# A change to a kernel

A Trainium2 kernel in Tile for eight cores. Each change is traced through the code before it is run; then its result is given, and at the end why.

## The reference

~~~python
import numpy as np
import jax
import jax.numpy as jnp
def _softmax(x, axis=-1):
    return jax.nn.softmax(x, axis=axis)
def _gelu(x):
    return jax.nn.gelu(x, approximate=True)
def _silu(x):
    return jax.nn.silu(x)
def _sigmoid(x):
    return jax.nn.sigmoid(x)
def _layernorm(x, axis=-1, eps=1e-05):
    m = jnp.mean(x, axis=axis, keepdims=True)
    v = jnp.var(x, axis=axis, keepdims=True)
    return (x - m) / jnp.sqrt(v + eps)
def _scatter_add(tgt, idx, src, axis=0):
    return tgt.at[idx].add(src)
def _segment_sum(src, seg, n):
    return jax.ops.segment_sum(src, seg, n)
kernel_name = 'mk_adj_preln_d1_adj_r2_0ad647'
def setup_float32(seed: int=0):
    np.random.seed(seed)
    _w = jnp.asarray
    def _rec_inputs():
        import jax
        import jax.numpy as jnp
        _gk = jax.random.key(0)
        x = 7.22e-05 + 1 * jax.random.normal(jax.random.fold_in(_gk, 1), (64, 128, 1024), jnp.float32)
        _a = jax.random.bernoulli(jax.random.fold_in(_gk, 2), 0.0625, (128, 128))
        _a = jnp.logical_or(_a, jnp.swapaxes(_a, -1, -2))
        _a = jnp.logical_or(_a, jnp.eye(128, dtype=bool))
        _af = _a.astype(jnp.float32)
        _af = _af * jax.random.uniform(jax.random.fold_in(_gk, 3), (128, 128), jnp.float32, 0.05, 0.27663)
        adj = _af
        return (x, adj)
    x, adj = _rec_inputs()
    def _L0_gnn_setup():
        import jax, jax.numpy as jnp
        import numpy as np
        N, B, T = (1024, 16, 128)
        key = jax.random.key(0)
        k1, k2, k3, k4 = jax.random.split(key, 4)
        x = jax.random.normal(k1, (B, T, N), dtype=jnp.float32)
        weight = jax.random.normal(k2, (T, T), dtype=jnp.float32) * (1.0 / np.sqrt(T))
        bias = jax.random.normal(k3, (T,), dtype=jnp.float32) * 0.01
        u = jax.random.uniform(k4, (N * N, 2), dtype=jnp.float32, minval=1e-06, maxval=1.0 - 1e-06)
        gumbel = -jnp.log(-jnp.log(u))
        return {'x': x, 'weight': weight, 'bias': bias, 'gumbel': gumbel}
    _L0_gnn_all = _L0_gnn_setup()
    _L0_gnn_in = {k: v for k, v in _L0_gnn_all.items() if k in ('bias', 'gumbel')}
    del _L0_gnn_all
    return {'x': x, 'adj': adj, 'L0_gnn_bias': _L0_gnn_in['bias'], 'L0_gnn_gumbel': _L0_gnn_in['gumbel']}
def reference_float32(x, adj, L0_gnn_bias, L0_gnn_gumbel):
    import jax
    import jax.numpy as jnp
    def _L0_gnn_ref(x, weight, bias, gumbel):
        import jax, jax.numpy as jnp
        import numpy as np
        N, B, T = (1024, 16, 128)
        xp = jnp.transpose(x, (2, 0, 1))
        n = xp.shape[0]
        xs = jax.lax.stop_gradient(xp)
        x_avg = xs.mean(axis=1)
        x_norm = x_avg / jnp.maximum(jnp.linalg.norm(x_avg, axis=-1, keepdims=True), 1e-12)
        sim = (x_norm @ x_norm.T + 1.0) * 0.5
        sim_flat = sim.reshape(-1)
        score0 = sim_flat + gumbel[:, 0]
        score1 = 1.0 - sim_flat + gumbel[:, 1]
        adj = (score0 > score1).astype(xp.dtype).reshape(n, n)
        adj_sym = jnp.clip(adj + adj.T, 0.0, 1.0)
        nmask = jnp.clip(adj_sym + jnp.eye(n, dtype=xp.dtype), 0.0, 1.0)
        common = nmask @ nmask.T
        max_common = common.max()
        valid = adj_sym * (common > 1.0).astype(xp.dtype) > 0
        struct = jnp.where(valid, common / max_common * common, 0.0)
        W = adj * struct
        deg = W.sum(axis=0)
        dinv = jnp.where(deg > 0, deg ** (-0.5), 0.0)
        Wn = dinv[:, None] * W * dinv[None, :]
        xw = jnp.einsum('nbt,to->nbo', xp, weight)
        out = jnp.einsum('sd,sbt->dbt', Wn, xw) + bias
        return jnp.transpose(out, (1, 2, 0))
    h = jnp.maximum(_layernorm(x, axis=-1), 0.0)
    x = x + _L0_gnn_ref(h, adj, L0_gnn_bias, L0_gnn_gumbel)
    return x
_drawn_inputs = setup_float32
def setup_float32(seed=0):
    import zlib
    import numpy as np
    out = dict(_drawn_inputs(seed))
    spreads = {}
    factors = {'L0_gnn_bias': 8.0, 'L0_gnn_gumbel': 12.466}
    for name, (base, spread) in spreads.items():
        noise = np.random.default_rng([zlib.crc32(name.encode()), seed]).standard_normal(out[name].shape)
        drawn = base * np.exp(spread * noise) if base else spread * noise
        out[name] = jnp.asarray(drawn.astype(out[name].dtype))
    for name, factor in factors.items():
        out[name] = (out[name] * factor).astype(out[name].dtype)
    return out
def setup_inputs():
    return {k: jnp.asarray(v).astype(jnp.bfloat16) for k, v in setup_float32(0).items()}
def reference(**inputs):
    out = reference_float32(**{k: v.astype(jnp.float32) for k, v in inputs.items()})
    return jax.tree.map(lambda v: v.astype(jnp.bfloat16), out)
~~~

## The kernel

This version passes the check below.

~~~python
import numpy as np
import concourse.bass as bass
from concourse import mybir
from concourse.libnrt import get_dma_mask_from_physical, logical_to_physical_core_id, PhysicalAddress
GROUPS = [list(range(8))]
ACT = mybir.ActivationFunctionType
ALU = mybir.AluOpType
ET = mybir.EngineType
BF = mybir.dt.bfloat16
F32 = mybir.dt.float32
FP16 = mybir.dt.float16
PACK = 2048.0
ROUND = 1.5 * 2.0 ** 23
EPS = 1e-5
LN_SCALE = float(2.0 ** 40)
def input_shard_spec():
    return {}
def _core(arm, r):
    return PhysicalAddress.from_phys(logical_to_physical_core_id(arm.logical - arm.logical % 8 + r))
def _engines(mask):
    return bin(mask).count("1")
def _after(tc, inst, dep):
    tc.add_manual_dep(inst.ins, dep.ins.name,
                      mybir.DependencyInfo(mybir.DependencyClass.Sync, mybir.DependencyReason.DATA), reason="order")
def kernel(tc, ins, outs):
    nc = tc.nc
    x, adj, bias, gum = ins["x"], ins["adj"], ins["L0_gnn_bias"], ins["L0_gnn_gumbel"]
    out = outs[0]
    V, S, G, T = nc.vector, nc.scalar, nc.gpsimd, nc.tensor
    ptab = np.arange(128)
    consts = np.zeros((128, 128 + 16 + 8), np.float32)
    consts[:, :128] = np.eye(128)
    consts[ptab, 128 + ptab % 16] = 1.0
    consts[ptab, 144 + ptab // 16] = 1.0
    ctab = nc.inline_tensor(consts)
    pid_s = nc.sync.partition_id()
    gview = gum[:, :].rearrange("(h r e j) two -> h r e (j two)", h=2, r=8, e=64, j=1024)
    def gather(cc, pieces, between=None):
        for arm in tc.SwitchCoreId([ET.Pool], n=128):
            rank = arm.logical % 8
            to = _core(arm, 0)
            if rank != 0:
                mask = get_dma_mask_from_physical(arm.pa.phys, to.phys)
                for i, (src, dst, sem) in enumerate(pieces):
                    if between and i == 6:
                        between()
                    cc.remote_dma(dst[:, rank - 1, :], src, remote_sem=sem,
                                  pid=to.pnc, routing_id=to.rid, dma_engine_mask=mask)
            else:
                cc.wait_entry_barrier(synchronizes=[])
                if between:
                    between()
                n = sum(_engines(get_dma_mask_from_physical(_core(arm, r).phys, arm.pa.phys)) for r in range(1, 8))
                for src, dst, sem in pieces:
                    cc.wait_inc(sem, n, acquire=[dst])
            if between:
                cc.wait_inc(cc.sems[19], nc.gpsimd.remote_dma_broadcast_local_sem_inc, acquire_for_writing=[wps[2][:]],
                            block_collective=True)
    keep = tc.alloc_tile_pool(name="keep", bufs=1)
    ps = tc.alloc_tile_pool(name="ps", bufs=1, space=bass.MemoryType.PSUM)
    xb = keep.tile([128, 8, 1024], BF, name="xb")
    xw = keep.tile([128, 8, 1024], BF, name="xw")
    y = [[None if h == 0 and b < 2 else keep.tile([128, 512], BF, name=f"y{h}_{b}") for b in range(8)] for h in range(2)]
    wall0 = keep.tile([128, 2, 8, 256], BF, name="wall0")
    wall1 = keep.tile([128, 8, 512], BF, name="wall1")
    wps = [keep.tile([128, n, 64], BF, name=f"wp{k}") for k, n in enumerate((4, 4, 8))]
    hb = keep.tile([128, 8, 1024], BF, name="hb")
    wt = keep.tile([128, 128], BF, name="wt")
    wb = keep.tile([128, 8, 128], BF, name="wb")
    w = keep.tile([128, 8, 128], BF, name="w")
    ones = keep.tile([128, 128], BF, name="ones")
    fill = keep.tile([128, 512], BF, name="fill")
    sto = keep.tile([128, 8, 2], F32, name="sto")
    tiny = keep.tile([128, 1], F32, name="tiny")
    lg = keep.tile([128, 129], F32, name="lg")
    dgr = keep.tile([128, 129], F32, name="dgr")
    dinv_all = keep.tile([128, 8], F32, name="dinv_all")
    dcols = keep.tile([128, 8, 1], F32, name="dcols")
    dcn = keep.tile([128, 1], F32, name="dcn")
    bias_f = keep.tile([128, 1], F32, name="bias_f")
    yq = [[keep.tile([128, 256], BF, name=f"yq{b}{k}") for k in range(2)] for b in range(2)]
    bank = lambda n=512: ps.tile([128, n], F32, tag="bank", bufs=7, name="bank")
    pair = lambda: [bank(), bank()]
    with tc.sbuf_pool(name="early", bufs=1) as early:
        mm = early.tile([128, 1024], BF, name="mm")
        c2 = early.tile([128, 1024], BF, name="c2")
        c1 = early.tile([128, 512], FP16, name="c1")
        minus = early.tile([128, 128], FP16, name="minus")
        bcol = early.tile([128, 1], BF, name="bcol")
        xt = early.tile([128, 8, 1024], BF, name="xt")
        ct = early.tile([128, 152], F32, name="ct")
        grow = early.tile([128, 1024, 2], BF, name="grow")
        gcol = early.tile([128, 2, 8, 64, 2], BF, name="gcol")
        xa = early.tile([128, 1024], BF, name="xa")
        sta = early.tile([128, 64, 2], F32, name="sta")
        xs = [early.tile([128, 2, 8, 64], FP16, name=f"nma{k}") for k in range(4)]
        junk = ps.tile([128, 512], F32, tag="junk", bufs=1, name="junk")
        S.preload_act_table_set("natural_log_exp_and_others")
        gv2 = gum[:, :].rearrange("(c p h r e) two -> h r p c (e two)", c=8, p=128, h=2, r=8, e=64)
        for arm in tc.SwitchCoreId([ET.SP], n=128):
            r = arm.logical % 8
            for bo in range(8):
                nc.sync.dma_start(out=xt[:, bo, :], in_=x[8 * bo:8 * bo + 8, 16 * r:16 * r + 16, :])
                if bo == 3:
                    nc.sync.dma_start(out=ct[:], in_=ctab[:, :])
            for h in range(2):
                nc.sync.dma_start(out=grow[64 * h:64 * h + 64, :, :],
                                  in_=gview[h, r, :, :].rearrange("e (j two) -> e j two", two=2))
            for h in range(2):
                nc.sync.dma_start(out=gcol[:, h, :, :, :].rearrange("p c e two -> p c (e two)"), in_=gv2[h, r, :, :, :])
            nc.sync.dma_start(out=wt[:], in_=adj[:, :])
            nc.sync.dma_start(out=bcol[:], in_=bias.rearrange("(p a) -> p a", a=1))
        xbl = [nc.sync.dma_start(out=xb[:, 2 * q:2 * q + 2, :],
                                 in_=x[bass.ds(pid_s * 8 + 2 * q, 2), :, :].rearrange("b t n -> t b n"))
               for q in range(4)]
        ident = ct[:, 0:128]
        sel = ct[:, 128:144]
        msk = ct[:, 144:152]
        G.memset(ones[:], 1.0)
        G.memset(fill[:], 1.0)
        epsc = early.tile([128, 1], F32, name="epsc")
        G.memset(epsc[:], EPS)
        lnb = early.tile([128, 2], F32, name="lnb")
        G.memset(lnb[:, 0:1], float(0.5 * np.log(LN_SCALE)))
        G.memset(lnb[:, 1:2], float(-0.5 * np.log(LN_SCALE)))
        G.memset(tiny[:], 1e-18)
        floor = early.tile([128, 1], F32, name="floor")
        G.memset(floor[:], LN_SCALE * 1e-32)
        sel64 = early.tile([128, 16], F32, name="sel64")
        negi = early.tile([128, 1, 128], F32, name="negi")
        with tc.collective(replica_groups=GROUPS, sems=24,
                           shared_outs=[xa[:], sta[:], *[t[:] for t in xs], dcols[:], wall0[:]]) as cc, \
                tc.manual_schedule(engines={ET.PE, ET.Activation, ET.DVE, ET.Pool}):
            def busy(n, rhs):
                for _ in range(n):
                    T.matmul(junk[:], lhsT=ones[:], rhs=rhs, start=True, stop=True)
            nmr = early.tile([128, 8, 2], F32, name="nmr")
            var = early.tile([128, 8], F32, name="var")
            lnv = early.tile([128, 8], F32, name="lnv")
            selr = early.tile([128, 8, 16], BF, name="selr")
            drow = early.tile([128, 1024], F32, name="drow")
            dcol = early.tile([128, 8, 128], F32, name="dcol")
            dmin = early.tile([128, 8, 128], F32, name="dmin")
            pav = pair()
            hs = {}
            def total(bo):
                scv = early.tile([128, 1024], BF, name="scv", bufs=2)
                V.tensor_scalar(out=scv[:], in0=xt[:, bo, :], scalar1=-1.0 / 1024, scalar2=0.0,
                                op0=ALU.mult, op1=ALU.add, accum_out=nmr[:, bo, 0:1])
                scr = early.tile([128, 1024], BF, name="scr", bufs=2)
                S.activation(scr[:], xt[:, bo, :], ACT.Square, bias=nmr[:, bo, 0:1], accum_out=var[:, bo:bo + 1])
            def total_shifted(bo):
                x0 = xt[:, bo, 0:1]
                scr = early.tile([128, 1024], BF, name="scr", bufs=2)
                raw = early.tile([128, 2], F32, name="raw", bufs=2)
                S.activation(scr[:], xt[:, bo, :], ACT.Square, scale=-1.0, bias=x0, accum_out=raw[:, 0:1])
                scv = early.tile([128, 1024], BF, name="scv", bufs=2)
                V.tensor_scalar(out=scv[:], in0=xt[:, bo, :], scalar1=-1.0 / 1024, scalar2=0.0,
                                op0=ALU.mult, op1=ALU.add, accum_out=nmr[:, bo, 0:1])
                off = early.tile([128, 2], F32, name="off", bufs=2)
                G.tensor_tensor(out=off[:, 0:1], in0=nmr[:, bo, 0:1], in1=x0, op=ALU.add)
                G.tensor_tensor(out=off[:, 1:2], in0=off[:, 0:1], in1=off[:, 0:1], op=ALU.mult)
                G.tensor_scalar(out=var[:, bo:bo + 1], in0=off[:, 1:2], scalar1=-1024.0, scalar2=raw[:, 0:1], op0=ALU.mult, op1=ALU.add)
            def relu(bo, E=V):
                hs[bo] = early.tile([128, 1024], BF, name="h0", bufs=8)
                E.tensor_scalar(out=hs[bo][:], in0=xt[:, bo, :], scalar1=nmr[:, bo, 0:1], scalar2=0.0,
                                op0=ALU.add, op1=ALU.max)
            def rstd(a, z):
                S.activation(lnv[:, a:z], var[:, a:z], ACT.Ln, scale=1.0 / 1024, bias=epsc[:])
                S.activation(nmr[:, a:z, 1], lnv[:, a:z], ACT.Exp, scale=-0.5)
            def select(bo, E):
                if E is S:
                    S.mul(selr[:, bo, :], sel64[:], nmr[:, bo, 1:2])
                else:
                    E.tensor_scalar(out=selr[:, bo, :], in0=sel64[:], scalar1=nmr[:, bo, 1:2], scalar2=1.0,
                                    op0=ALU.mult, op1=ALU.mult)
            def average(bo):
                for q in range(2):
                    T.matmul(pav[q][0:16, :], lhsT=selr[:, bo, :],
                             rhs=hs[bo][:, 512 * q:512 * q + 512],
                             start=(bo == 0), stop=(bo == 7))
            def stats(bo):
                st6 = early.tile([128, 2, 6], F32, name="st6", bufs=2)
                for q in range(2):
                    V.bn_stats(out=st6[:, q, :], in_=xt[:, bo, 512 * q:512 * q + 512])
                ag = early.tile([128, 2], F32, name="ag", bufs=2)
                V.bn_aggr(out=ag[:], in_=st6[:].rearrange("p a b -> p (a b)"))
                V.tensor_scalar(out=nmr[:, bo, 0:1], in0=ag[:, 0:1], scalar1=-1.0, scalar2=None, op0=ALU.mult)
                V.tensor_scalar(out=var[:, bo:bo + 1], in0=ag[:, 1:2], scalar1=1024.0, scalar2=None, op0=ALU.mult)
            busy(8, fill[:])
            pid_v = nc.vector.partition_id()
            total_shifted(0)
            total_shifted(1)
            G.tensor_scalar(out=sel64[:], in0=sel, scalar1=1.0 / 64, scalar2=1.0, op0=ALU.mult, op1=ALU.mult)
            G.tensor_scalar(out=negi[:, 0, :], in0=ident, scalar1=-1e30, scalar2=1.0, op0=ALU.mult, op1=ALU.mult)
            G.tensor_scalar(out=minus[:], in0=ident, scalar1=1.0 / PACK - 1.0, scalar2=1.0, op0=ALU.mult, op1=ALU.mult)
            relu(0)
            busy(2, hs[0][:, 0:512])
            total(2)
            relu(1)
            busy(3, hs[1][:, 0:512])
            total(3)
            relu(2)
            busy(2, hs[2][:, 0:512])
            rstd(0, 4)
            total(4)
            relu(3)
            for bo in range(4):
                select(bo, G)
                average(bo)
            total(5)
            relu(4)
            rstd(4, 6)
            total(6)
            relu(5)
            stats(7)
            busy(1, fill[:])
            for bo in (4, 5):
                select(bo, V)
                average(bo)
            relu(6)
            relu(7)
            rstd(6, 8)
            for bo in (6, 7):
                select(bo, V)
                average(bo)
            for q in range(4):
                sl = slice(256 * q, 256 * q + 256)
                G.tensor_tensor(out=drow[:, sl], in0=grow[:, sl, 1], in1=grow[:, sl, 0], op=ALU.subtract)
            def thresholds(E, q, n):
                E.tensor_tensor(out=dcol[:, q:q + n].rearrange("p c (h e) -> p h c e", h=2), in0=gcol[:, :, q:q + n, :, 1],
                                in1=gcol[:, :, q:q + n, :, 0], op=ALU.subtract)
            for q in range(4):
                thresholds(G, q, 1)
            dro = drow[:].rearrange("p (h r e) -> p h r e", h=2, r=8)[:, :, bass.ds(pid_v, 1), :]
            V.tensor_tensor(out=dro, in0=dro, in1=negi[:].rearrange("p a (h e) -> p h a e", h=2), op=ALU.add)
            thresholds(V, 4, 2)
            thresholds(V, 6, 2)
            dT = pair()
            for c in range(8):
                T.transpose(out=dT[c // 4][:, 128 * (c % 4):128 * (c % 4) + 128], in_=drow[:, 128 * c:128 * c + 128], identity=ident)
            pay = early.tile([16, 1024], BF, name="pay")
            V.tensor_copy(out=pay[:, 0:512], in_=pav[0][0:16, :])
            evac = S.copy(pay[:, 512:1024], pav[1][0:16, :])
            for q in (1, 2):
                _after(tc, xbl[q], evac)
            inc = cc.remote_dma_broadcast_einops(xa[:], pay[:], remote_sem=cc.sems[0], repeat="R p f -> S (R p) f")
            cc.wait_inc(cc.sems[0], inc, acquire=[xa[:]])
            dTv = [t[:].rearrange("p (c d) -> p c d", c=4) for t in dT]
            strhs = early.tile([128, 8, 8, 2], F32, name="strhs")
            for k in range(2):
                V.tensor_tensor(out=strhs[:, :, :, k], in0=nmr[:, :, k].unsqueeze(2).to_broadcast([128, 8, 8]),
                                in1=msk.unsqueeze(1).to_broadcast([128, 8, 8]), op=ALU.mult)
            pst = bank(128)
            T.matmul(pst[0:16, :], lhsT=sel, rhs=strhs[:].rearrange("p a b c -> p (a b c)"), start=True, stop=True)
            pays = early.tile([16, 64, 2], F32, name="pays")
            S.copy(pays[:].rearrange("p a b -> p (a b)"), pst[0:16, :])
            inc = cc.remote_dma_broadcast_einops(sta[:], pays[:], remote_sem=cc.sems[1], repeat="R p b k -> S (R p) b k")
            cc.wait_inc(cc.sems[1], inc, acquire=[sta[:]])
            def minimum(c, n):
                V.tensor_tensor(out=dmin[:, c:c + n], in0=dTv[c // 4][:, c % 4:c % 4 + n], in1=dcol[:, c:c + n], op=ALU.min)
            minimum(0, 4)
            busy(3, fill[:])
            xo = early.tile([128, 128], BF, name="xo")
            own = xa[:].rearrange("p (h r e) -> p h r e", h=2, r=8)[:, :, bass.ds(pid_v, 1), :]
            view = lambda t: t[:].rearrange("p (h a e) -> p h a e", h=2, a=1)
            sqo = early.tile([128, 128], BF, name="sqo")
            V.tensor_tensor(out=view(sqo), in0=own, in1=own, op=ALU.mult)
            sq = early.tile([128, 1024], BF, name="sq")
            xah = [slice(0, 512), slice(512, 1024)]
            V.tensor_tensor(out=sq[:, xah[0]], in0=xa[:, xah[0]], in1=xa[:, xah[0]], op=ALU.mult)
            V.tensor_copy(out=view(xo), in_=own)
            V.tensor_tensor(out=sq[:, xah[1]], in0=xa[:, xah[1]], in1=xa[:, xah[1]], op=ALU.mult)
            pn, pnc = bank(128), [bank(4), bank(4)]
            T.matmul(pn[:], lhsT=ones[:], rhs=sqo[:], start=True, stop=True)
            rn = early.tile([128, 8], F32, name="rn")
            nj = early.tile([128, 128], F32, name="nj")
            S.activation(nj[:], pn[:], ACT.Ln, scale=LN_SCALE, bias=floor[:])
            def squares(h):
                for c in range(4):
                    T.matmul(pnc[h][:, c:c + 1], lhsT=sq[:, 512 * h + 128 * c:512 * h + 128 * c + 128], rhs=ones[:, 0:1],
                             start=True, stop=True)
            def inverse(h):
                r = rn[:, 4 * h:4 * h + 4]
                V.tensor_scalar(out=r, in0=pnc[h][:], scalar1=1e-24, scalar2=None, op0=ALU.max)
                S.activation(r, r, ACT.Ln, scale=LN_SCALE)
                S.activation(r, r, ACT.Exp, scale=-0.5, bias=lnb[:, 0:1])
            squares(0)
            squares(1)
            busy(2, fill[:])
            S.activation(nj[:], nj[:], ACT.Exp, scale=-0.5, bias=lnb[:, 0:1])
            inverse(0)
            xd = early.tile([128, 128], BF, name="xd")
            minimum(4, 2)
            V.scalar_tensor_tensor(out=xd[:], in0=nj[:], scalar=1e12, in1=xo[:], op0=ALU.min, op1=ALU.mult)
            inverse(1)
            minimum(6, 2)
            pc = [bank(256), bank(384), bank(384)]
            pcc = lambda c: pc[(c + 1) // 3][:, 128 * max(c if c < 2 else (c - 2) % 3, 0):][:, 0:128]
            nm = early.tile([128, 8, 128], FP16, name="nm")
            nms = early.tile([128, 8, 128], FP16, name="nms")
            pk = early.tile([128, 8, 64], FP16, name="pk")
            am = early.tile([128, 8, 128], BF, name="am")
            for c in range(8):
                T.matmul(pcc(c), lhsT=xa[:, 128 * c:128 * c + 128], rhs=xd[:], start=True, stop=True)
            def hidden_s(b):
                S.activation(hb[:, b, :], xb[:, b, :], ACT.Relu, bias=sto[:, b, 0:1])
            def mask(c):
                V.scalar_tensor_tensor(out=nm[:, c, :], in0=pcc(c), scalar=rn[:, c:c + 1],
                                       in1=dmin[:, c, :], op0=ALU.mult, op1=ALU.is_gt)
            def send(k):
                cs = slice(2 * k, 2 * k + 2)
                V.scalar_tensor_tensor(out=pk[:, cs, :], in0=nm[:, cs, 0:64], scalar=PACK - 1,
                                       in1=nm[:, cs, 64:128], op0=ALU.mult, op1=ALU.add)
                inc = cc.remote_dma_broadcast_einops(xs[k][:], pk[:, cs, :], remote_sem=cc.sems[2 + k], repeat="R p c f -> S p c R f")
                cc.wait_inc(cc.sems[2 + k], inc, acquire=[xs[k][:]])
                S.mul(nms[:, cs, :], nm[:, cs, :], 1.0 / PACK)
            mask(0)
            mask(1)
            mask(2)
            send(0)
            mask(3)
            mask(4)
            send(1)
            V.tensor_copy(out=sto[:], in_=sta[:, bass.ds(pid_v * 8, 8), :])
            hidden_s(0)
            mask(5)
            mask(6)
            send(2)
            mask(7)
            send(3)
            hidden_s(1)
            busy(9, fill[:])
            amf = am[:].rearrange("p c d -> p (c d)")
            wf = w[:].rearrange("p c d -> p (c d)")
            for b in range(8):
                lastw = G.tensor_scalar(out=wb[:, b, :], in0=wt[:], scalar1=sto[:, b, 1:2], scalar2=1.0,
                                        op0=ALU.mult, op1=ALU.mult)
            tc.hold_ready_signals(GROUPS, lastw.ins, stream="land")
            def hidden(b):
                V.tensor_scalar(out=hb[:, b, :], in0=xb[:, b, :], scalar1=sto[:, b, 0:1], scalar2=0.0, op0=ALU.add, op1=ALU.max)
            hidden_s(2)
            G.tensor_copy(out=bias_f[:], in_=bcol[:])
            for c in range(8):
                i = V.scalar_tensor_tensor(out=am[:, c, :], in0=pcc(c), scalar=rn[:, c:c + 1],
                                           in1=dcol[:, c, :], op0=ALU.mult, op1=ALU.is_gt)
                if c == 3:
                    _after(tc, xbl[3], i)
            pcm, pch = bank(), bank()
            def hw(b):
                px = pair()
                for c in range(8):
                    T.matmul(px[c // 4][:, 128 * (c % 4):128 * (c % 4) + 128], lhsT=hb[:, b, 128 * c:128 * c + 128], rhs=wb[:, b, :], start=True, stop=True)
                return px
            def hw_out(b, px):
                for q in range(2):
                    S.copy(xw[:, 4 * q:4 * q + 4, 128 * b:128 * b + 128], px[q][:].rearrange("p (c o) -> p c o", c=4))
            def common(k, p):
                for c in range(2):
                    for q in range(4):
                        T.matmul(p[:, 128 * q:128 * q + 128], lhsT=xs[k][:, c, 2 * q:2 * q + 2, :].rearrange("p r e -> p (r e)"),
                                 rhs=nms[:, 2 * k + c, :], start=(k == 0 and c == 0 and q == 0), stop=(p is pcm and k == 3 and c == 1 and q == 3))
            common(0, pcm)
            common(0, pch)
            for k in (1, 2, 3):
                common(k, pcm)
            for k in (1, 2, 3):
                common(k, pch)
            lo, hi = slice(0, 512), slice(512, 1024)
            V.tensor_scalar(out=c1[:], in0=pcm[:], scalar1=ROUND, scalar2=ROUND, op0=ALU.add, op1=ALU.subtract)
            T.matmul(pch[:], lhsT=minus[:], rhs=c1[:], start=False, stop=True)
            px0 = hw(0)
            S.square(c2[:, lo], c1[:])
            S.activation(c2[:, hi], pch[:], ACT.Square, scale=PACK)
            V.scalar_tensor_tensor(out=mm[:, lo], in0=c1[:], scalar=1.0, in1=amf[:, lo], op0=ALU.is_gt, op1=ALU.mult)
            V.tensor_tensor(out=wf[:, lo], in0=mm[:, lo], in1=c2[:, lo], op=ALU.mult)
            V.scalar_tensor_tensor(out=mm[:, hi], in0=pch[:], scalar=1.5 / PACK, in1=amf[:, hi], op0=ALU.is_gt, op1=ALU.mult)
            V.tensor_tensor(out=wf[:, hi], in0=mm[:, hi], in1=c2[:, hi], op=ALU.mult)
            pdg = bank(129)
            hw_out(0, px0)
            px1 = hw(1)
            busy(1, fill[:])
            for c in range(8):
                T.matmul(pdg[:, 0:128], lhsT=ones[:], rhs=w[:, c, :], start=(c == 0), stop=False)
                T.matmul(pdg[:, 128:129], lhsT=w[:, c, :], rhs=ones[:, 0:1], start=False, stop=(c == 7))
            S.activation(lg[:], pdg[:], ACT.Ln, bias=tiny[:])
            S.activation(dgr[:], lg[:], ACT.Exp, scale=-0.5)
            for b in (3, 4, 5):
                hidden(b)
            V.scalar_tensor_tensor(out=dcn[:], in0=pdg[:, 128:129], scalar=0.0, in1=dgr[:, 128:129], op0=ALU.is_gt, op1=ALU.mult)
            inc = cc.remote_dma_broadcast_einops(dcols[:], dcn[:], remote_sem=cc.sems[23], repeat="R p h -> S p R h")
            cc.wait_inc(cc.sems[23], inc, acquire=[dcols[:]])
            def wnorm(k, c0, c1, e0):
                V.tensor_tensor(out=wps[k][:], in0=w[:, c0:c1, e0:e0 + 64],
                                in1=dgr[:, e0:e0 + 64].unsqueeze(1).to_broadcast([128, c1 - c0, 64]), op=ALU.mult)
            def weights(k):
                wnorm(k, 4 * k, 4 * k + 4, 0)
                inc = cc.remote_dma_broadcast_einops(wall0[:, k], wps[k][:].rearrange("p c e -> p (c e)"),
                                                     remote_sem=cc.sems[21 + k], repeat="R p f -> S p R f")
                cc.wait_inc(cc.sems[21 + k], inc, acquire=[wall0[:, k]])
            weights(0)
            weights(1)
            w0 = wall0[:].rearrange("p k d (c e) -> p k c d e", c=4)
            w1 = wall1[:].rearrange("p d (c e) -> p c d e", c=8)
            def scale(b, cs=range(8)):
                for c in cs:
                    V.tensor_scalar(out=xw[:, c, 128 * b:128 * b + 128], in0=xw[:, c, 128 * b:128 * b + 128],
                                    scalar1=dinv_all[:, c:c + 1], scalar2=None, op0=ALU.mult)
            def scale_s(b):
                for c in range(8):
                    S.mul(xw[:, c, 128 * b:128 * b + 128], xw[:, c, 128 * b:128 * b + 128], dinv_all[:, c:c + 1])
            def first(b, po0, p0, cs):
                for c in cs:
                    for q in p0:
                        last = T.matmul(po0[q][:], lhsT=xw[:, c, 128 * b:128 * b + 128], rhs=w0[:, c // 4, c % 4, 4 * q:4 * q + 4],
                                 start=(c == 0), stop=(c == 7))
                return last
            def halves(b, po0):
                for q in range(2):
                    V.scalar_tensor_tensor(out=yq[b][q][:], in0=po0[q][:], scalar=bias_f[:], in1=xb[:, b, 256 * q:256 * q + 256],
                                           op0=ALU.add, op1=ALU.add)
            hw_out(1, px1)
            for b in (2, 3):
                hw_out(b, hw(b))
            for half in range(2):
                for h in range(2):
                    V.tensor_copy(out=dinv_all[64 * half:64 * half + 64, 4 * h:4 * h + 4],
                                  in_=dcols[64 * h:64 * h + 64].rearrange("p (q two) a -> p two (q a)", two=2)[:, half, :])
            scale(0)
            wnorm(2, 0, 8, 64)
            scale(1)
            busy(4, fill[:])
            hw_out(4, hw(4))
            po0, po1 = [bank(256), bank(256)], [bank(256), bank(256)]
            first(0, po0, (0, 1), range(4))
            busy(1, fill[:])
            first(0, po0, (0,), range(4, 8))
            first(0, po0, (1,), range(4, 8))
            first(1, po1, (0,), range(8))
            lastp = first(1, po1, (1,), range(8))
            halves(0, po0)
            scale(2)
            halves(1, po1)
            hidden(6)
            hidden(7)
            scale_s(3)
    with tc.sbuf_pool(name="landp", bufs=1) as lp:
        pieces = [(h, b) for h in range(2) for b in range(8)][2:]
        land = {p: lp.tile([128, 7, 512], BF, name="land%d_%d" % p) for p in [(0, 0), (0, 1)] + pieces}
        with tc.collective(replica_groups=GROUPS, sems=20, stream="land",
                           shared_outs=[wall1[:], *[t[:] for t in land.values()]]) as cc:
            def product(h, b):
                po = bank()
                for c in range(8):
                    i = T.matmul(po[:], lhsT=xw[:, c, 128 * b:128 * b + 128],
                                 rhs=w1[:, c] if h else w0[:, c // 4, c % 4], start=(c == 0), stop=(c == 7))
                    if c == 0 and h == 0:
                        tc.add_manual_dep(i.ins, lastp.ins.name, mybir.DependencyInfo(
                            mybir.DependencyClass.NoSync, mybir.DependencyReason.DATA), reason="order")
                V.scalar_tensor_tensor(out=y[h][b][:], in0=po[:], scalar=bias_f[:],
                                       in1=xb[:, b, 512 * h:512 * h + 512], op0=ALU.add, op1=ALU.add)
            sent = [(yq[b][q][:], land[0, b][:, :, 256 * q:256 * q + 256], cc.sems[14 + 2 * b + q]) for b in range(2) for q in range(2)]
            sent += [(y[h][b][:], land[h, b][:], cc.sems[i]) for i, (h, b) in enumerate(pieces)]
            with tc.manual_schedule(engines={ET.PE, ET.Activation, ET.DVE}):
                for b in range(2, 8):
                    product(0, b)
                    if b in (3, 4, 5):
                        hw_out(b + 2, hw(b + 2))
                    if 2 <= b < 6:
                        scale(b + 2)
            def second_half():
                cc.remote_dma_broadcast_einops(wall1[:], wps[2][:].rearrange("p c e -> p (c e)"),
                                               remote_sem=cc.sems[18], local_sem=cc.sems[19], repeat="R p f -> S p R f")
            gather(cc, sent[:10], second_half)
            cc.wait_inc(cc.sems[18], 16, acquire=[wall1[:]])
            with tc.manual_schedule(engines={ET.PE, ET.Activation, ET.DVE}):
                for b in range(8):
                    product(1, b)
            gather(cc, sent[10:])
        ov = out.rearrange("(r b) o n -> b o r n", b=8)
        for arm in tc.SwitchCoreId([ET.SP], n=128):
            if arm.logical % 8 == 0:
                def own(h, b):
                    nc.sync.dma_start(out=out[b, :, 512 * h:512 * h + 512], in_=y[h][b][:])
                def rest(h, b, a=0, z=512):
                    nc.sync.dma_start(out=ov[b, :, 1:8, 512 * h + a:512 * h + z], in_=land[h, b][:, :, a:z])
                def own_q(b, q):
                    nc.sync.dma_start(out=out[b, :, 256 * q:256 * q + 256], in_=yq[b][q][:])
                own_q(0, 0)
                own_q(0, 1)
                rest(0, 0, 0, 256)
                own_q(1, 0)
                own_q(1, 1)
                rest(0, 0, 256, 512)
                own(0, 2)
                rest(0, 1, 0, 256)
                rest(0, 1, 256, 512)
                for i, p in enumerate(pieces):
                    if i + 1 < len(pieces):
                        own(*pieces[i + 1])
                    rest(*p)
    ps.release()
    keep.release()
~~~

## The check

Each version is built for the chip and then run in the instruction-level simulator with its race detector on. The run must end, and the outputs must be finite and agree with the reference within bounds. A version can fail by a data race, a semaphore race, a deadlock, NaN or inf, wrong values, a read of memory that it has not written, or a refusal by the build. The simulator fills memory that was never written with NaN and refuses most reads of bytes that still belong to an earlier tile. Tile gives a tile its slot at its first write; tiles of one tag take their slots in the order in which the code first writes them, while other ready work may be reordered; a deadlock over slots is found when the kernel is built.

## Change 1, to the kernel above

~~~diff
--- before.py
+++ after.py
@@ -54,7 +54,7 @@
                 for src, dst, sem in pieces:
                     cc.wait_inc(sem, n, acquire=[dst])
             if between:
-                cc.wait_inc(cc.sems[19], nc.gpsimd.remote_dma_broadcast_local_sem_inc, acquire_for_writing=[wps[2][:]],
+                cc.wait_inc(cc.sems[19], nc.gpsimd.remote_dma_broadcast_local_sem_inc, acquire_for_writing=[w[:]],
                             block_collective=True)
     keep = tc.alloc_tile_pool(name="keep", bufs=1)
     ps = tc.alloc_tile_pool(name="ps", bufs=1, space=bass.MemoryType.PSUM)
@@ -63,7 +63,11 @@
     y = [[None if h == 0 and b < 2 else keep.tile([128, 512], BF, name=f"y{h}_{b}") for b in range(8)] for h in range(2)]
     wall0 = keep.tile([128, 2, 8, 256], BF, name="wall0")
     wall1 = keep.tile([128, 8, 512], BF, name="wall1")
-    wps = [keep.tile([128, n, 64], BF, name=f"wp{k}") for k, n in enumerate((4, 4, 8))]
+    dd = keep.tile([128, 1024], F32, name="dd")
+    drow2 = keep.tile([2, 2, 8, 64], BF, name="drow2")
+    hi2 = keep.tile([2, 128], BF, name="hi2")
+    pay2 = keep.tile([2, 128], BF, name="pay2")
+    negm = keep.tile([128, 1], F32, name="negm")
     hb = keep.tile([128, 8, 1024], BF, name="hb")
     wt = keep.tile([128, 128], BF, name="wt")
     wb = keep.tile([128, 8, 128], BF, name="wb")
@@ -128,8 +132,8 @@
         G.memset(floor[:], LN_SCALE * 1e-32)
         sel64 = early.tile([128, 16], F32, name="sel64")
         negi = early.tile([128, 1, 128], F32, name="negi")
-        with tc.collective(replica_groups=GROUPS, sems=24,
-                           shared_outs=[xa[:], sta[:], *[t[:] for t in xs], dcols[:], wall0[:]]) as cc, \
+        with tc.collective(replica_groups=GROUPS, sems=25,
+                           shared_outs=[xa[:], sta[:], *[t[:] for t in xs], dcols[:], drow2[:], wall0[:]]) as cc, \
                 tc.manual_schedule(engines={ET.PE, ET.Activation, ET.DVE, ET.Pool}):
             def busy(n, rhs):
                 for _ in range(n):
@@ -193,10 +197,11 @@
             total_shifted(1)
             G.tensor_scalar(out=sel64[:], in0=sel, scalar1=1.0 / 64, scalar2=1.0, op0=ALU.mult, op1=ALU.mult)
             G.tensor_scalar(out=negi[:, 0, :], in0=ident, scalar1=-1e30, scalar2=1.0, op0=ALU.mult, op1=ALU.mult)
+            G.tensor_scalar(out=negm[:], in0=ct[:, 1:2], scalar1=-1.0, scalar2=1.0, op0=ALU.mult, op1=ALU.mult)
             G.tensor_scalar(out=minus[:], in0=ident, scalar1=1.0 / PACK - 1.0, scalar2=1.0, op0=ALU.mult, op1=ALU.mult)
+            total(2)
             relu(0)
             busy(2, hs[0][:, 0:512])
-            total(2)
             relu(1)
             busy(3, hs[1][:, 0:512])
             total(3)
@@ -367,6 +372,10 @@
             for k in (1, 2, 3):
                 common(k, pch)
             lo, hi = slice(0, 512), slice(512, 1024)
+            def weights(k):
+                inc = cc.remote_dma_broadcast_einops(wall0[:, k].rearrange("p d (c e) -> p d c e", c=4), w[:, 4 * k:4 * k + 4, 0:64],
+                                                     remote_sem=cc.sems[21 + k], repeat="R p c e -> S p R c e")
+                cc.wait_inc(cc.sems[21 + k], inc, acquire=[wall0[:, k]])
             V.tensor_scalar(out=c1[:], in0=pcm[:], scalar1=ROUND, scalar2=ROUND, op0=ALU.add, op1=ALU.subtract)
             T.matmul(pch[:], lhsT=minus[:], rhs=c1[:], start=False, stop=True)
             px0 = hw(0)
@@ -374,8 +383,10 @@
             S.activation(c2[:, hi], pch[:], ACT.Square, scale=PACK)
             V.scalar_tensor_tensor(out=mm[:, lo], in0=c1[:], scalar=1.0, in1=amf[:, lo], op0=ALU.is_gt, op1=ALU.mult)
             V.tensor_tensor(out=wf[:, lo], in0=mm[:, lo], in1=c2[:, lo], op=ALU.mult)
+            weights(0)
             V.scalar_tensor_tensor(out=mm[:, hi], in0=pch[:], scalar=1.5 / PACK, in1=amf[:, hi], op0=ALU.is_gt, op1=ALU.mult)
             V.tensor_tensor(out=wf[:, hi], in0=mm[:, hi], in1=c2[:, hi], op=ALU.mult)
+            weights(1)
             pdg = bank(129)
             hw_out(0, px0)
             px1 = hw(1)
@@ -390,60 +401,66 @@
             V.scalar_tensor_tensor(out=dcn[:], in0=pdg[:, 128:129], scalar=0.0, in1=dgr[:, 128:129], op0=ALU.is_gt, op1=ALU.mult)
             inc = cc.remote_dma_broadcast_einops(dcols[:], dcn[:], remote_sem=cc.sems[23], repeat="R p h -> S p R h")
             cc.wait_inc(cc.sems[23], inc, acquire=[dcols[:]])
-            def wnorm(k, c0, c1, e0):
-                V.tensor_tensor(out=wps[k][:], in0=w[:, c0:c1, e0:e0 + 64],
-                                in1=dgr[:, e0:e0 + 64].unsqueeze(1).to_broadcast([128, c1 - c0, 64]), op=ALU.mult)
-            def weights(k):
-                wnorm(k, 4 * k, 4 * k + 4, 0)
-                inc = cc.remote_dma_broadcast_einops(wall0[:, k], wps[k][:].rearrange("p c e -> p (c e)"),
-                                                     remote_sem=cc.sems[21 + k], repeat="R p f -> S p R f")
-                cc.wait_inc(cc.sems[21 + k], inc, acquire=[wall0[:, k]])
-            weights(0)
-            weights(1)
+            V.tensor_copy(out=hi2[:], in_=dgr[0:2, 0:128])
+            V.scalar_tensor_tensor(out=pay2[:], in0=hi2[:], scalar=negm[0:2, :], in1=dgr[0:2, 0:128], op0=ALU.mult, op1=ALU.add)
+            inc = cc.remote_dma_broadcast_einops(drow2[:], pay2[:].rearrange("p (h e) -> p h e", h=2),
+                                                 remote_sem=cc.sems[24], repeat="R p h e -> S p h R e")
+            cc.wait_inc(cc.sems[24], inc, acquire=[drow2[:]])
             w0 = wall0[:].rearrange("p k d (c e) -> p k c d e", c=4)
             w1 = wall1[:].rearrange("p d (c e) -> p c d e", c=8)
             def scale(b, cs=range(8)):
                 for c in cs:
                     V.tensor_scalar(out=xw[:, c, 128 * b:128 * b + 128], in0=xw[:, c, 128 * b:128 * b + 128],
                                     scalar1=dinv_all[:, c:c + 1], scalar2=None, op0=ALU.mult)
-            def scale_s(b):
+            def scale_s(b, cs=range(8)):
+                for c in cs:
+                    S.mul(xw[:, c, 128 * b:128 * b + 128], xw[:, c, 128 * b:128 * b + 128], dinv_all[:, c:c + 1])
+            def hw_out_scaled(b, px):
                 for c in range(8):
-                    S.mul(xw[:, c, 128 * b:128 * b + 128], xw[:, c, 128 * b:128 * b + 128], dinv_all[:, c:c + 1])
+                    S.mul(xw[:, c, 128 * b:128 * b + 128], px[c // 4][:, 128 * (c % 4):128 * (c % 4) + 128], dinv_all[:, c:c + 1])
+            def residual(po, out, h, b, a, z):
+                V.tensor_tensor(out=po[:], in0=po[:], in1=dd[:, 512 * h + a:512 * h + z], op=ALU.mult)
+                V.scalar_tensor_tensor(out=out[:], in0=po[:], scalar=bias_f[:], in1=xb[:, b, 512 * h + a:512 * h + z],
+                                       op0=ALU.add, op1=ALU.add)
             def first(b, po0, p0, cs):
                 for c in cs:
                     for q in p0:
                         last = T.matmul(po0[q][:], lhsT=xw[:, c, 128 * b:128 * b + 128], rhs=w0[:, c // 4, c % 4, 4 * q:4 * q + 4],
                                  start=(c == 0), stop=(c == 7))
                 return last
-            def halves(b, po0):
-                for q in range(2):
-                    V.scalar_tensor_tensor(out=yq[b][q][:], in0=po0[q][:], scalar=bias_f[:], in1=xb[:, b, 256 * q:256 * q + 256],
-                                           op0=ALU.add, op1=ALU.add)
+            def half(b, po, q):
+                residual(po[q], yq[b][q], 0, b, 256 * q, 256 * q + 256)
             hw_out(1, px1)
-            for b in (2, 3):
-                hw_out(b, hw(b))
-            for half in range(2):
+            hw_out(2, hw(2))
+            pdd = pair()
+            busy(3, fill[:])
+            for h in range(2):
+                T.matmul(pdd[h][:], lhsT=ones[0:2, :], rhs=drow2[:, h].rearrange("p r e -> p (r e)"), start=True, stop=True)
+            for half_ in range(2):
                 for h in range(2):
-                    V.tensor_copy(out=dinv_all[64 * half:64 * half + 64, 4 * h:4 * h + 4],
-                                  in_=dcols[64 * h:64 * h + 64].rearrange("p (q two) a -> p two (q a)", two=2)[:, half, :])
-            scale(0)
-            wnorm(2, 0, 8, 64)
-            scale(1)
-            busy(4, fill[:])
-            hw_out(4, hw(4))
-            po0, po1 = [bank(256), bank(256)], [bank(256), bank(256)]
-            first(0, po0, (0, 1), range(4))
-            busy(1, fill[:])
-            first(0, po0, (0,), range(4, 8))
-            first(0, po0, (1,), range(4, 8))
+                    V.tensor_copy(out=dinv_all[64 * half_:64 * half_ + 64, 4 * h:4 * h + 4],
+                                  in_=dcols[64 * h:64 * h + 64].rearrange("p (q two) a -> p two (q a)", two=2)[:, half_, :])
+            scale_s(0, (6, 7))
+            S.copy(dd[:, 0:512], pdd[0][:])
+            scale(0, range(6))
+            scale(1, range(4))
+            px3 = hw(3)
+            po0 = [bank(256), bank(256)]
+            first(0, po0, (0,), range(8))
+            first(0, po0, (1,), range(8))
+            half(0, po0, 0)
+            scale(1, range(4, 8))
+            half(0, po0, 1)
+            po1 = [bank(256), bank(256)]
             first(1, po1, (0,), range(8))
             lastp = first(1, po1, (1,), range(8))
-            halves(0, po0)
-            scale(2)
-            halves(1, po1)
+            S.copy(dd[:, 512:1024], pdd[1][:])
+            scale_s(2)
+            hw_out_scaled(3, px3)
+            half(1, po1, 0)
+            half(1, po1, 1)
             hidden(6)
             hidden(7)
-            scale_s(3)
     with tc.sbuf_pool(name="landp", bufs=1) as lp:
         pieces = [(h, b) for h in range(2) for b in range(8)][2:]
         land = {p: lp.tile([128, 7, 512], BF, name="land%d_%d" % p) for p in [(0, 0), (0, 1)] + pieces}
@@ -457,20 +474,17 @@
                     if c == 0 and h == 0:
                         tc.add_manual_dep(i.ins, lastp.ins.name, mybir.DependencyInfo(
                             mybir.DependencyClass.NoSync, mybir.DependencyReason.DATA), reason="order")
-                V.scalar_tensor_tensor(out=y[h][b][:], in0=po[:], scalar=bias_f[:],
-                                       in1=xb[:, b, 512 * h:512 * h + 512], op0=ALU.add, op1=ALU.add)
+                residual(po, y[h][b], h, b, 0, 512)
             sent = [(yq[b][q][:], land[0, b][:, :, 256 * q:256 * q + 256], cc.sems[14 + 2 * b + q]) for b in range(2) for q in range(2)]
             sent += [(y[h][b][:], land[h, b][:], cc.sems[i]) for i, (h, b) in enumerate(pieces)]
             with tc.manual_schedule(engines={ET.PE, ET.Activation, ET.DVE}):
                 for b in range(2, 8):
                     product(0, b)
-                    if b in (3, 4, 5):
-                        hw_out(b + 2, hw(b + 2))
-                    if 2 <= b < 6:
-                        scale(b + 2)
+                    if b < 6:
+                        hw_out_scaled(b + 2, hw(b + 2))
             def second_half():
-                cc.remote_dma_broadcast_einops(wall1[:], wps[2][:].rearrange("p c e -> p (c e)"),
-                                               remote_sem=cc.sems[18], local_sem=cc.sems[19], repeat="R p f -> S p R f")
+                cc.remote_dma_broadcast_einops(wall1[:].rearrange("p d (c e) -> p d c e", c=8), w[:, :, 64:128],
+                                               remote_sem=cc.sems[18], local_sem=cc.sems[19], repeat="R p c e -> S p R c e")
             gather(cc, sent[:10], second_half)
             cc.wait_inc(cc.sems[18], 16, acquire=[wall1[:]])
             with tc.manual_schedule(engines={ET.PE, ET.Activation, ET.DVE}):
~~~

### Trace

1. The hunks in order:
   - `gather`: the acquire on `sems[19]` moves from `wps[2]` to `w`.
   - `keep`: `wps` goes; `dd`, `drow2`, `hi2`, `pay2`, `negm` come.
   - First collective: 25 sems, and `drow2` joins `shared_outs`.
   - Pool writes `negm`; `total(2)` moves ahead of `relu(0)`.
   - `weights(k)` now sends `w[:, 4k:4k+4, 0:64]` raw on sems 21/22, right after each half of `wf`.
   - `wnorm` goes; `hi2` and `pay2` are made and `pay2` is broadcast on `sems[24]`.
   - New helpers `hw_out_scaled`, `residual`, `half`; the tail of the first block is reordered, with `pdd`, `dd` and `px3`.
   - `product` ends in `residual`; the second block drains `hw(4..7)` scaled; `second_half` sends `w[:, :, 64:128]`.

2. Space, since `keep` grows under `landp`. Bytes per partition:
   - `xb`, `xw`, `hb`: 49152; `y`: 14×1024 = 14336; both walls 16384. Running 79872.
   - `dd` 4096, `drow2` 2048, `hi2`+`pay2` 512, `negm` 32. Running 86560.
   - `wt` 256, `wb`+`w` 4096, `ones` 256, `fill` 1024, `sto` 64, `tiny` 32, `lg`+`dgr` 1088, four small tiles 128, `yq` 2048. Running 95552.
   - `land`: 16×7×512×2 = 114688. Total 210240.

   The Trainium skill gives 224 KiB less 16 KiB, about 208 KiB. That leaves about 2,600 bytes. With `early`, about 93 KB, the sum is smaller. It fits, narrowly.

3. Is the algebra still the reference? Before, the weights carried the destination factor `dgr`; now they are raw and `residual` multiplies `po` by `dd` before bias. The factor depends only on the output column, so it leaves the sum over sources. Bias and `xb` are added after the multiply, as required. The source factor `dinv_all` stays on `xw`. Raw `w` is a bf16 square of counts, and PSUM sums it in fp32, so range is no concern.

4. Does `dd` hold the right value? `negm` is `-ct[:, 1]`: column 1 of the identity gives 0 on partition 0 and -1 on partition 1. So `pay2[0]` is `dgr` rounded to bf16 and `pay2[1]` is `dgr - hi2`, the remainder. All rows of `dgr[:, 0:128]` agree because `pdg[:, 0:128]` uses `lhsT=ones`. A K=2 matmul with `ones[0:2, :]` adds both parts on all 128 partitions, good to roughly 16 bits.

   Column order: `drow2[p, h, R, e]` flattens to 64R+e inside bank h, so `dd[512h+64R+e]` is core R's `dgr[64h+e]`. That is the `(h r e)` split used for `xa`. For h=1, R=7, e=63 the column is 1023. The order agrees.

5. Zero degree: `Ln(1e-18)` then `Exp(-0.5·)` gives `dgr` = 1e9, finite in bf16. The whole `w` column is then zero, `po` is exactly 0, and 0×1e9 = 0. On the source side `dcn` still masks with `is_gt`. No NaN arises here.

6. Operand legality.
   - `residual` line one has one PSUM input, one SBUF input and an fp32 PSUM output, which the Trainium skill allows for VectorE.
   - Line two has one PSUM input.
   - `hi2`, `negm[0:2]`, `dgr[0:2]` all start at partition 0, so the different-quadrant hang the skill describes is absent.
   - `negm` is written by Pool from SBUF.
   - `S.mul` from PSUM with a [128,1] scale is ACTIVATE's per-partition pointer operand.
   - Each `pdd[h]` output is 512 fp32, one bank.

7. Shapes of the sends. `wall0[:, k]` is [128, 8, 256], viewed p d c e = [128, 8, 4, 64]; the source is [128, 4, 64]; the pattern puts R at d. The read view `p k c d e` with c=4 matches. `wall1` viewed [128, 8, 8, 64] takes `w[:, :, 64:128]` = [128, 8, 64]. `drow2` [2, 2, 8, 64] takes [2, 2, 64]. Source runs are now 128 bytes: `second_half` has 128×8 per destination, 8192 for eight destinations. At 16 B each that is half of a 16-partition, 16 KiB ring, and far below any per-engine 65,535. Shape and count fit.

8. Is `w` overwritten while a broadcast reads it? `weights(0)` reads chunks 0..3, all written by `wf[:, lo]`; the later `wf[:, hi]` writes chunks 4..7, disjoint bytes. Nothing writes `w` afterwards, so the late `second_half` read meets no writer, and the `acquire_for_writing=[w[:]]` names the buffer actually sent. `hi2`, `pay2`, `drow2`, `dd` each have their own bytes in `keep` and no second round of writes.

9. Semaphores. Used in the first collective: 0, 1, 2..5, 21, 22, 23, 24, each with one broadcast and one wait; 25 sems cover index 24. If `wait_inc` holds Pool, each core still sends before it waits on the same semaphore, in one order (21, 22, 23, 24) everywhere. `dcn` and `pay2` depend on `pdg` and local work, not on a received `wall0`. No cycle.

10. Bank slots, seven, by first write: `pcm`1, `pch`2, `px0`3-4, `px1`5-6, `pdg`7 (first written after `hw(1)`). Then `px2`, `pdd`, `px3`, `po0` and `po1` are first written in that order, each in slots that are free by then; the releases are `c1` for `pcm`, `c2[:, hi]`/`mm[:, hi]` for `pch`, `hw_out(0)` for `px0`, `hw_out(1)` for `px1`, `dcn` for `pdg`, `hw_out(2)` for `px2` and the first `S.copy(dd...)` for `pdd[0]`. Next block: `product(0,2)`, `hw(4)` and `product(0,3)` are first written in that order, and the second `S.copy`, `hw_out_scaled(3, px3)`, `half(0, po0, 0)` and `half(0, po0, 1)` free the slots of `pdd[1]`, `px3` and `po0`. Every release stands earlier on its engine and waits on nothing later.

11. Could the interleaving of VectorE and TensorE lock? TensorE: `pdd`, `hw(3)`, `first(0)` q0, q1, `first(1)`. VectorE: `scale(0, 0..5)`, `scale(1, 0..3)`, `half(0,0)`, `scale(1, 4..7)`, `half(0,1)`. `first(1)` needs `scale(1, 4..7)`, which needs only `first(0)` q0 by way of `half(0,0)`. ScalarE does chunks 6, 7 of b=0 and `dd[:, 0:512]` before. No loop.

12. Is each `xw` batch scaled exactly once? b=0: V 0..5, S 6..7. b=1: V 0..3 and 4..7. b=2: `scale_s(2)`. b=3: `hw_out_scaled(3, px3)`. b=4..7: the loop with b=2..5 gives `b + 2`. `product(0, 4)` follows `hw(4)`; `hb` 6 and 7 come from `hidden` in the first block. All eight are covered.

13. The `total(2)` move: its `scv` and `scr` reuse the slot of `total_shifted(0)`, whose sole accesses are earlier writes. `relu(0)` still follows its `nmr`. The loop variable `half_` no longer hides the new function `half`. Closed.

14. Weighing: no fault was met. The tightest points are about 2,600 spare bytes and finer-grained broadcasts. The riskiest new access is the raw read of `w` by the broadcasts; it closes because the last write to `w` is `V.tensor_tensor(out=wf[:, hi], ...)`, ahead of `weights(1)` and `second_half`. The forecast is a pass.

Verdict before the run: it passes the check (chance of passing: 86 in 100).

### Result

The version passed the check.

## Why change 1 passed

A near version gave wrong values:

~~~text
AssertionError: relative error 1.286553e+03 > 2e-2
assert 1286.5531383404414 < 0.02
~~~

From that version to this one:

~~~diff
--- before.py
+++ after.py
@@ -449,10 +449,10 @@
             first(0, po0, (0,), range(8))
             first(0, po0, (1,), range(8))
+            half(0, po0, 0)
+            scale(1, range(4, 8))
+            half(0, po0, 1)
             po1 = [bank(256), bank(256)]
             first(1, po1, (0,), range(8))
             lastp = first(1, po1, (1,), range(8))
-            half(0, po0, 0)
-            scale(1, range(4, 8))
-            half(0, po0, 1)
             S.copy(dd[:, 512:1024], pdd[1][:])
             scale_s(2)
~~~

The easiest thing to break here is the order of scaling and reading for batch 1. `scale(1, range(4))` runs early, but chunks 4 to 7 still hold the raw output of `hw_out(1, px1)`. The passing version writes `scale(1, range(4, 8))` before `first(1, po1, (0,), range(8))`, so the matmuls read scaled `xw`.

The near version differs only there: both `first(1, ...)` calls stand before `scale(1, range(4, 8))`. A dependency tracker follows the code's order, so the matmuls read unscaled chunks 4 to 7 and the scaling merely waits for that read. Nothing races and nothing is unwritten. Four of eight chunks enter `po1` without the source factor `dinv_all`, the inverse square root of a degree summed from squared counts, so their terms are far too large. That fits the finite `relative error 1.286553e+03`; the message names no element, but the first 512 columns of batch 1 are likely.

The deciding rule is that Tile orders accesses to a tile as the code writes them: a read written before an in-place update gets the value before it. `product(1, 1)` comes after both scalings, so it should be unaffected (not run separately). `half(0, po0, 0)` and `half(0, po0, 1)` moved too, but their inputs are only `po0`, `dd`, `bias_f` and `xb`, and they write only `po0` and `yq`, so no value of `xw` depends on them.

The trace in hindsight. The forecast was right. Step 11 decided the central point: it said `first(1)` "needs `scale(1, 4..7)`", the dependency the near version loses, though it asked only whether the engines could lock. Step 12 counted the scalings per batch without testing that batch 1's preceded its reads, and step 14 named the raw read of `w` as riskiest instead. Recounted: 95552 + 114688 = 210240, leaving about 2,600 of about 212,800, and 8192 × 16 = 131072 is half of 262144. Step 9's "If `wait_inc` holds Pool" rested on a guess: by default it holds no engine, so that doubt falls away. Step 7's ring estimate was also a guess. The pass settles the space and build doubts, not the chip.

To carry over. When an in-place scaling is split into pieces interleaved with matmuls, check that every piece for each batch is written before the first matmul that reads those chunks; counting that each is scaled once is not enough.
